# First GCN phase: operand low halves moved from GpSimd to VectorE, and the bound, degree and small-transpose steps rescheduled earlier in the attribute loop

A Trainium2 kernel in raw Bass, reviewed for correctness before it was run.

## The reference

~~~python
import numpy as np
import jax
import jax.numpy as jnp
def _softmax(x, axis=-1):
    return jax.nn.softmax(x, axis=axis)
def _gelu(x):
    return jax.nn.gelu(x, approximate=True)
def _silu(x):
    return jax.nn.silu(x)
def _sigmoid(x):
    return jax.nn.sigmoid(x)
def _layernorm(x, axis=-1, eps=1e-05):
    m = jnp.mean(x, axis=axis, keepdims=True)
    v = jnp.var(x, axis=axis, keepdims=True)
    return (x - m) / jnp.sqrt(v + eps)
def _scatter_add(tgt, idx, src, axis=0):
    return tgt.at[idx].add(src)
def _segment_sum(src, seg, n):
    return jax.ops.segment_sum(src, seg, n)
kernel_name = 'mk_gnn_preln_d2_gnn_r8_f19c20'
def setup_inputs(seed: int=0):
    np.random.seed(seed)
    _w = jnp.asarray
    def _rec_inputs():
        import jax
        import jax.numpy as jnp
        _gk = jax.random.key(seed)
        x = -0.000202 + 1 * jax.random.normal(jax.random.fold_in(_gk, 1), (6250, 128), jnp.float32)
        _s = jax.random.randint(jax.random.fold_in(_gk, 2), (100000,), 0, 6250, jnp.int32)
        _d = jax.random.randint(jax.random.fold_in(_gk, 3), (100000,), 0, 6250, jnp.int32)
        _loop = jnp.arange(6250, dtype=jnp.int32)
        src = jnp.concatenate([_s, _d, _loop])
        dst = jnp.concatenate([_d, _s, _loop])
        _o = jnp.argsort(dst, stable=True)
        src = src[_o]
        dst = dst[_o]
        edge_attr_64 = 0.000189758 + 1.00013 * jax.random.normal(jax.random.fold_in(_gk, 12), (206250, 64), jnp.float32)
        return (x, src, dst, edge_attr_64)
    x, src, dst, edge_attr_64 = _rec_inputs()
    def _L0_gnn_setup():
        import jax, jax.numpy as jnp
        import numpy as np
        N, E, IN, HID = (6250, 200000, 128, 128)
        def _gcn(x, W, b, src, dst, norm):
            h = x @ W
            msg = h[src] * norm[:, None]
            out = jax.ops.segment_sum(msg, dst, num_segments=N)
            return out + b
        key = jax.random.key(seed)
        k0, k1, k2, k3 = jax.random.split(key, 4)
        x = jax.random.normal(k0, (N, IN), dtype=jnp.float32)
        edges = jax.random.randint(k1, (2, E), 0, N, dtype=jnp.int64)
        W1 = jax.random.normal(k2, (IN, HID), dtype=jnp.float32) * (1.0 / np.sqrt(IN))
        b1 = jnp.zeros((HID,), jnp.float32)
        W2 = jax.random.normal(k3, (HID, IN), dtype=jnp.float32) * (1.0 / np.sqrt(HID))
        b2 = jnp.zeros((IN,), jnp.float32)
        return {'x': x, 'edges': edges, 'W1': W1, 'b1': b1, 'W2': W2, 'b2': b2}
    _L0_gnn_all = _L0_gnn_setup()
    _L0_gnn_in = {k: v for k, v in _L0_gnn_all.items() if k in ('W1', 'b1', 'W2', 'b2')}
    del _L0_gnn_all
    def _L1_gnn_setup():
        import jax, jax.numpy as jnp
        import numpy as np
        N_NODES = 6250
        N_EDGES = 100000
        N_GRAPHS = 64
        NEG_SLOPE = 0.01
        def leaky_relu(x):
            return jnp.where(x >= 0, x, NEG_SLOPE * x)
        key = jax.random.key(seed)
        ks = jax.random.split(key, 10)
        x = jax.random.normal(ks[0], (N_NODES, 128), dtype=jnp.float32)
        edge_index = jax.random.randint(ks[1], (2, N_EDGES), 0, N_NODES, dtype=jnp.int64)
        edge_attr = jax.random.normal(ks[2], (N_EDGES, 64), dtype=jnp.float32)
        u = jax.random.normal(ks[3], (N_GRAPHS, 64), dtype=jnp.float32)
        batch = jnp.sort(jax.random.randint(ks[4], (N_NODES,), 0, N_GRAPHS, dtype=jnp.int64))
        s1 = 1.0 / np.sqrt(256)
        w1 = jax.random.uniform(ks[5], (256, 256), jnp.float32, -s1, s1)
        b1 = jnp.zeros((256,), jnp.float32)
        w2 = jax.random.uniform(ks[6], (256, 256), jnp.float32, -s1, s1)
        b2 = jnp.zeros((256,), jnp.float32)
        w3 = jax.random.uniform(ks[7], (256, 128), jnp.float32, -s1, s1)
        b3 = jnp.zeros((128,), jnp.float32)
        return {'x': x, 'edge_index': edge_index, 'edge_attr': edge_attr, 'u': u, 'batch': batch, 'w1': w1, 'b1': b1, 'w2': w2, 'b2': b2, 'w3': w3, 'b3': b3}
    _L1_gnn_all = _L1_gnn_setup()
    _L1_gnn_in = {k: v for k, v in _L1_gnn_all.items() if k in ('u', 'w1', 'b1', 'w2', 'b2', 'w3', 'b3')}
    del _L1_gnn_all
    return {'x': x, 'src': src, 'dst': dst, 'edge_attr_64': edge_attr_64, 'L0_gnn_W1': _L0_gnn_in['W1'], 'L0_gnn_b1': _L0_gnn_in['b1'], 'L0_gnn_W2': _L0_gnn_in['W2'], 'L0_gnn_b2': _L0_gnn_in['b2'], 'L1_gnn_u': _L1_gnn_in['u'], 'L1_gnn_w1': _L1_gnn_in['w1'], 'L1_gnn_b1': _L1_gnn_in['b1'], 'L1_gnn_w2': _L1_gnn_in['w2'], 'L1_gnn_b2': _L1_gnn_in['b2'], 'L1_gnn_w3': _L1_gnn_in['w3'], 'L1_gnn_b3': _L1_gnn_in['b3']}
def reference(x, src, dst, edge_attr_64, L0_gnn_W1, L0_gnn_b1, L0_gnn_W2, L0_gnn_b2, L1_gnn_u, L1_gnn_w1, L1_gnn_b1, L1_gnn_w2, L1_gnn_b2, L1_gnn_w3, L1_gnn_b3):
    import jax
    import jax.numpy as jnp
    def _L0_gnn_ref(x, edges, W1, b1, W2, b2):
        import jax, jax.numpy as jnp
        import numpy as np
        N, E, IN, HID = (6250, 200000, 128, 128)
        def _gcn(x, W, b, src, dst, norm):
            h = x @ W
            msg = h[src] * norm[:, None]
            out = jax.ops.segment_sum(msg, dst, num_segments=N)
            return out + b
        self_loop = jnp.arange(N, dtype=edges.dtype)
        src = jnp.concatenate([edges[0], self_loop])
        dst = jnp.concatenate([edges[1], self_loop])
        deg = jax.ops.segment_sum(jnp.ones_like(dst, dtype=x.dtype), dst, num_segments=N)
        dis = jax.lax.rsqrt(jnp.maximum(deg, 1.0))
        norm = dis[src] * dis[dst]
        h = jax.nn.relu(_gcn(x, W1, b1, src, dst, norm))
        h = jax.nn.relu(_gcn(h, W2, b2, src, dst, norm))
        return (x + h) * 0.5
    def _L1_gnn_ref(x, edge_index, edge_attr, u, batch, w1, b1, w2, b2, w3, b3):
        import jax, jax.numpy as jnp
        import numpy as np
        N_NODES = 6250
        N_EDGES = 100000
        N_GRAPHS = 64
        NEG_SLOPE = 0.01
        def leaky_relu(x):
            return jnp.where(x >= 0, x, NEG_SLOPE * x)
        col = edge_index[1]
        agg = jax.ops.segment_sum(edge_attr, col, num_segments=x.shape[0])
        h = jnp.concatenate([x, agg, u[batch]], axis=1)
        h = leaky_relu(h @ w1 + b1)
        h = leaky_relu(h @ w2 + b2)
        return h @ w3 + b3
    edge_index = jnp.stack([src, dst])
    batch0 = jnp.zeros((6250,), jnp.int32)
    h = jnp.maximum(_layernorm(x, axis=-1), 0.0)
    x = x + _L0_gnn_ref(h, edge_index, L0_gnn_W1, L0_gnn_b1, L0_gnn_W2, L0_gnn_b2)
    h = jnp.maximum(_layernorm(x, axis=-1), 0.0)
    x = x + _L1_gnn_ref(h, edge_index, edge_attr_64, L1_gnn_u, batch0, L1_gnn_w1, L1_gnn_b1, L1_gnn_w2, L1_gnn_b2, L1_gnn_w3, L1_gnn_b3)
    return x
_drawn_inputs = setup_inputs
def setup_inputs(seed=0):
    import zlib
    import numpy as np
    out = dict(_drawn_inputs(seed))
    spreads = {'L0_gnn_b1': (0.0, 0.579),
     'L0_gnn_b2': (0.0, 0.332),
     'L1_gnn_b1': (0.0, 0.652),
     'L1_gnn_b2': (0.0, 0.1),
     'L1_gnn_b3': (0.0, 0.1)}
    factors = {}
    for name, (base, spread) in spreads.items():
        noise = np.random.default_rng([zlib.crc32(name.encode()), seed]).standard_normal(out[name].shape)
        drawn = base * np.exp(spread * noise) if base else spread * noise
        out[name] = jnp.asarray(drawn.astype(out[name].dtype))
    for name, factor in factors.items():
        out[name] = (out[name] * factor).astype(out[name].dtype)
    return out
~~~

## The kernel before

This version passed the check below.

Parts that the change does not touch are left out, as marked.

~~~python
import itertools
from contextlib import ExitStack
import concourse.bass as bass
from concourse import mybir
ALU = mybir.AluOpType
ACT = mybir.ActivationFunctionType
AX = mybir.AxisListType
F32 = mybir.dt.float32
F16 = mybir.dt.float16
I32 = mybir.dt.int32
I16 = mybir.dt.int16
P = 128
N, F = 6250, 128
E = 206250
HI = -(-N // P)
NP = HI * P
TAIL = N - (HI - 1) * P
PN = 2
MV = PN * HI
WP = 4
WN = WP * PN
NW = NP // WN
GW = 8
UW = 4
UP = UW * WP
GU = GW // UW
GN = GW * WN
NG = NW // GW
BG = 7
NB = NG // BG
BN = BG * GN
HG = HI // BG
BP = BN // PN
TP = BP // 2
FETCHES = 2 * NB
AC = 10
AE = P * AC
AT = -(-E // AE)
OVER = AT * AE - E
AH = AT // 2
AW = 44
AQ = 3
AU = 6
AS = 3
AK = 512 // AH
TURNS = AT // (AQ * AU)
UNITS_A = AU * TURNS
BW = 4
RB = 4
CR = 3
GB = 5
SPLIT = [(k, min(GB, HI - k)) for k in range(0, HI, GB)]
EF = 64
HOT = AQ * AC * AW + EF - AW
EC = E // P
ET = E - P * EC
EDGES = ((P, slice(0, EC)), (ET, slice(EC, EC + 1)))
PADC = 2
EP = E + P * PADC
SB = 7
SR = 160
RA = AE // SR
RT = 2 * RA
NSR = RT * AH
SKIP = -(-OVER // SR)
LEAD = SKIP * SR - OVER
FAR = 1e6
ABOVE = 30000.0
CLIP = 1000
SC1 = 4096.0
TOP = 16384.0
EPS = 1e-5
ROUNDS = -(-E // P) + 1
AROUNDS = -(-NP // AW)
assert RA * SR == AE and SKIP < RA and 0 < LEAD < SR and 1024 < NSR <= 1408 and NP < ABOVE
assert OVER % AC == 0 and 0 < OVER < AE and TURNS * AQ * AU == AT and AU % AS == 0
def build(nc, x, src, dst, attr, W1, b1, W2, b2, u, w1, c1, w2, c2, w3, c3, out):
    with ExitStack() as top:
        def sb(name, shape, dt, ctx=top):
            return ctx.enter_context(nc.sbuf_tensor(name, shape, dt))
        def ps(name, shape, ctx):
            return ctx.enter_context(nc.psum_tensor(name, shape, F32))
        def sem(name, ctx=top):
            return ctx.enter_context(nc.semaphore(name))
        def scratch(name, shape, dt):
            return nc.dram_tensor(name, shape, dt, kind="Internal").ap()
# ... lines 87 to 100 left out
        scale2 = sb("scale2", [P, 1], F32)
        inv2 = sb("inv2", [P, 1], F32)
        W1_sb = sb("W1_sb", [P, F], F32)
        agg = sb("agg", [2 * EF, NP + AW], F32)
# ... lines 105 to 130 left out
        def inverse_root(ch, y, root, d, t):
            ch.link(nc.vector.reciprocal(y, root))
            ch.link(nc.vector.tensor_tensor(t, y, y, ALU.mult))
            ch.link(nc.vector.tensor_tensor(t, t, d, ALU.mult))
            ch.link(nc.vector.tensor_scalar(t, t, -0.5, 1.5, ALU.mult, ALU.add))
            ch.link(nc.vector.tensor_tensor(y, y, t, ALU.mult))
        def fetch_codes(pool, start, start_i, ql, indices, fetched, r, i, h):
            nc.gpsimd.tensor_copy(start_i[:, h, :], start[:, bass.ds(i * 4 + 2 * h, 2)]).then_inc(indices, 1)
# ... lines 139 to 143 left out
        def subtract_codes(pool, ql, fetched, relative, r, i, h):
            gate(pool, fetched[h], r * (NB // 2 * 32) + i * 32 + 32)
            nc.gpsimd.tensor_tensor(
                ql[:, h, :, :, 0], ql[:, h, :, :, 0],
                pcode[:, bass.ds(i * 4 + 2 * h, 2)].unsqueeze(2).to_broadcast([TP, 2, P]), ALU.subtract
            ).then_inc(relative, 1)
            gate(pool, relative, (r * NB + i * 2 + h) * 2 + 1)
# ... lines 151 to 156 left out
        TB = 4
        BATCH = [(k, min(TB, HI - k)) for k in range(0, HI, TB)]
# ... lines 159 to 170 left out
        g_all = sb("g_all", [P, HI, 2, F], F16)
        g_hi, g_lo = g_all[:, :, 0, :], g_all[:, :, 1, :]
        operand_ctx = top.enter_context(ExitStack())
        scaled = sb("scaled", [P, 2, GB, F], F32, operand_ctx)
        gap = sb("gap", [P, 6 * F], F32, operand_ctx)
        h = sb("h", [P, HI, F], F32, operand_ctx)
        with ExitStack() as ph:
# ... lines 178 to 213 left out
            ones_p = sb("ones_p", [P, 1], F32, ph)
            norm = sb("norm", [P, 1], F32, ph)
            bound = sb("bound", [P, 1], F32, ph)
            arows = sb("arows", [P, AU, AQ, AC, EF], F32, ph)
            hot = sb("ahot", [P, AS, HOT], F32, ph)
# ... lines 219 to 229 left out
            rank_p = ps("rank_p", [P, 512], ph)
            norm_p = rank_p[:, 0:1]
            fac_p = rank_p[0:HI, P:3 * P].rearrange("q (t p) -> q t p", p=P)
            HEADS = ((0, tp[:, 0, :]), (512, tp[:, 1, :]), (1024, rank_p[:, P:P + NSR - 1024]))
# ... lines 234 to 278 left out
            s_loaded = [sem(f"s_loaded{k}", ph) for k in range(AU)]
            s_hot = sem("s_hot", ph)
            s_summed = sem("s_summed", ph)
            s_turn = sem("s_turn", ph)
            s_moved = sem("s_moved", ph)
            s_square = sem("s_square", ph)
            s_norm_p = sem("s_norm_p", ph)
            s_norm = sem("s_norm", ph)
            s_bound = sem("s_bound", ph)
            s_pstart = sem("s_pstart", ph)
            s_sdis = sem("s_sdis1", ph)
            s_scaled = sem("s_scaled", ph)
            s_hi = sem("s_hi1", ph)
            s_lo = sem("s_lo1", ph)
            s_node = sem("s_node", ph)
            s_loops = sem("s_loops", ph)
            s_most = sem("s_most", ph)
            AFILL = [(t, c, min(AK, AC - c)) for t in range(2) for c in range(0, AC, AK)]
            def attr_rounds(eng):
# ... lines 298 to 301 left out
            def _(sp):
# ... lines 303 to 311 left out
                def load_edges():
                    sp.wait_ge(s_arel, 2)
                    sp.wait_ge(s_heads_p, len(HEADS))
                    for to, of in ((dst_i, dst), (src_i, src)):
                        sp.dma_start(to[:, 0:EC], of[0:P * EC].rearrange("(p c) -> p c", p=P)).then_inc(s_edges, 16)
# ... lines 317 to 319 left out
                def load_unit(r, i, k):
                    n = i * AU + k if r is None else (r * TURNS + i) * AU + k
                    if k == 0 and r is None:
                        at = max(i * (AU * AQ * AE) - OVER, 0)
                    elif k == 0:
                        at = sp.value_load(at_i[0:1, bass.ds(i, 1)], min_val=0, max_val=E - AE)
                    gate(sp, s_summed, n + 1)
# ... lines 327 to 331 left out
                for n in range(UNITS_A):
                    load_unit(None, n // AU, n % AU)
                    if n == AU - 1:
# ... lines 335 to 337 left out
                        sp.dma_start(h[0:TAIL, HI - 1, :], x[(HI - 1) * P:N, :]).then_inc(s_x, 16)
                    elif n == AU + 2:
                        load_edges()
                    elif n == AU + 10:
                        rounds = attr_rounds(sp)
                sp.wait_ge(s_const, 4)
# ... lines 344 to 354 left out
            def _(pool):
# ... lines 356 to 383 left out
                for k in range(HI):
                    if k % SB == 0:
                        pool.wait_ge(s_rows_i, k // SB + 1)
                    if k % SB == 0 and k >= RB * SB:
                        pool.wait_ge(s_recounted, k - (RB - 1) * SB)
                    nc.gpsimd.indirect_dma_start(
                        out=rows[:, k % (RB * SB), :], out_offset=None, in_=dst.rearrange("(r c) -> r c", c=1),
                        in_offset=bass.IndirectOffsetOnAxis(ap=row_i[:, k:k + 1], axis=0)).then_inc(s_rows[k // SB], 16)
                pool.wait_ge(s_bound, 3)
                nc.gpsimd.partition_all_reduce(bound[:, :], bound[:, :], P, bass.bass_isa.ReduceOp.max
                                               ).then_inc(s_bound, 1)
                pool.wait_ge(s_firstT, 1)
                pool.dma_start(first_d.rearrange("(p c) -> p c", p=HI), firstT[:, :]).then_inc(s_first_d, 16)
                pool.wait_ge(s_first_d, 16)
                pool.dma_start(startT[:, :], first_d.rearrange("(k p) -> k p", k=FETCHES)).then_inc(s_startT, 16)
                pool.wait_ge(s_disT, 1)
                pool.dma_start(dis_d.rearrange("(p c) -> p c", p=HI), disT[:, :]).then_inc(s_first_d, 16)
                def low_part(q):
                    k, n = SPLIT[q]
                    pool.wait_ge(s_hi, q + 1)
                    nc.gpsimd.tensor_tensor(g_lo[:, k:k + n, :], scaled[:, q % 2, 0:n, :], g_hi[:, k:k + n, :],
                                            ALU.subtract).then_inc(s_lo, 1)
                for q in range(3):
                    low_part(q)
                pool.wait_ge(s_pstart, 1)
                nc.gpsimd.tensor_copy(start_1[:, :], pstart[:, :]).then_inc(s_start1, 1)
                pool.wait_ge(s_start1, 1)
                pool.wait_ge(s_stored, 48)
                for h in range(2):
                    fetch_codes(pool, start_1, start_i1, ql_1, indices1, fetched1, 0, 0, h)
                low_part(3)
                for h in range(2):
                    subtract_codes(pool, ql_1, fetched1, relative1, 0, 0, h)
                for q in range(4, len(SPLIT)):
                    low_part(q)
                hold_rounds(pool, "pool", s_most)
            @block.vector
            def _(dve):
                ch = Chain(dve, s_dve)
                def make_hot(r, i, k):
                    n = (r * TURNS + i) * AU + k
                    dve.wait_ge(s_summed, n + 4)
                    nc.vector.tensor_tensor(
                        hot[:, k % AS, 0:AQ * AC * AW].rearrange("p (e n) -> p e n", n=AW),
# ... lines 428 to 431 left out
                    n = (r * TURNS + i) * AU + k
                    _, at = nc.values_load_multi_w_load_instructions(
                        base_i[0:1, bass.ds(i * AU + k, 1), 0:AQ].rearrange("a u q -> a (u q)"),
                        engines=[mybir.EngineType.DVE], min_val=0, max_val=NP)
                    dve.wait_ge(s_summed, n + (AU + 1))
                    for q in range(AQ):
                        dve.wait_ge(s_moved, n * AQ + (q + AS * AQ))
                        nc.vector.tensor_tensor(agg[:, bass.ds(at[q], AW)], agg[:, bass.ds(at[q], AW)],
                                                agg_p[:, k % AS, q * EF:q * EF + AW], ALU.add).then_inc(s_moved, 1)
                nc.vector.memset(h[:, HI - 1, :], 0.0).then_inc(s_pad, 1)
                dve.sem_inc(s_moved, AS * AQ)
                dve.wait_ge(s_iota, 1)
                nc.vector.tensor_scalar(below[:, :], rel[:, :], -1.0, None, ALU.is_equal)
                nc.vector.tensor_scalar(corner[:, :], rel[:, :], float(P - 1), None, ALU.is_equal)
                nc.vector.tensor_scalar(ident[:, :], rel[:, :], 0.0, None, ALU.is_equal).then_inc(s_iota, 1)
                ch.step(nc.vector.memset(inv[:, :], 1.0 / SC1))
                dve.wait_ge(s_adst, 64)
                ch.link(nc.vector.tensor_copy(base_q[:, :], adst[:, :, 0]))
                for t in range(2):
                    nc.vector.tensor_scalar(arel[:, t, :], adst[:, t, :], base_q[:, t:t + 1], None, ALU.subtract
                                            ).then_inc(s_arel, 1)
                ch_h = Chain(dve, s_heads_f)
# ... lines 454 to 456 left out
                ch_h.step(nc.vector.tensor_tensor(
                    spread[:, :, :], heads[:, :].unsqueeze(2).to_broadcast([AH, RT, AH]),
                    ident[0:AH, 0:AH].unsqueeze(1).to_broadcast([AH, RT, AH]), ALU.mult))
                dve.wait_ge(s_targets, 3)
                nc.vector.tensor_scalar(tgt[:, :], tgt[:, :], -0.5, None, ALU.add).then_inc(s_halfway, 1)
                dve.wait_ge(s_small_p, 2)
                dve.wait_ge(s_const, 4)
                ch.link(nc.vector.tensor_reduce(mx[:, 1:2], last_p[:, :], AX.X, ALU.max))
                ch.link(nc.vector.tensor_scalar(cap[:, :], cap[:, :], mx[:, 1:2], None, ALU.is_le,
                                                ALU.add, accum_out=rnd[:, :]))
                nc.vector.tensor_copy(rounds_i[:, 1:2], rnd[:, :]).then_inc(s_rounds, 1)
                dve.wait_ge(s_akept, len(AFILL))
                ch.link(nc.vector.memset(relT[0:OVER // AC, 1, :], FAR))
                ch.link(nc.vector.memset(hot[:, :, AQ * AC * AW:HOT], 0.0))
                make_hot(0, 0, 0)
                make_hot(0, 0, 1)
                dve.wait_ge(s_base, 2 * AQ)
                dve.wait_ge(s_const, 5)
                for n in range(UNITS_A):
                    if n + 2 < UNITS_A:
                        make_hot(0, (n + 2) // AU, (n + 2) % AU)
                    add_unit(0, n // AU, n % AU)
                    m = n - 2 * AU
                    if m < 0:
                        continue
                    if m == 0:
                        dve.wait_ge(s_x, 80)
                    if m < HI // SB:
                        for k in range(m * SB, (m + 1) * SB):
                            ch.step(nc.vector.bn_stats(stats[:, k, :], h[:, k, :]))
                    elif m == 7:
                        ch.wait()
                        for k in range(HI):
                            ch.step(nc.vector.bn_aggr(mean_var[:, k, :], stats[:, k, :]))
                        ch.wait()
                        nc.vector.tensor_scalar(var[:, :], mean_var[:, :, 1], EPS, None, ALU.add).then_inc(s_var, 1)
                    elif m == 16:
                        dve.wait_ge(s_root, 1)
                        inverse_root(ch, rstd[:, :], root[:, :], var[:, :], tmp[:, :])
                        nc.vector.scalar_tensor_tensor(out=shift[:, :], in0=mean_var[:, :, 0], scalar=-1.0,
                                                       in1=rstd[:, :], op0=ALU.mult, op1=ALU.mult).then_inc(s_shift, 1)
                    elif m == 9:
                        dve.wait_ge(s_node, 2)
                        ch.step(nc.vector.tensor_scalar(hi_n[:, :, :], node_i[:, :, :], P.bit_length() - 1, None,
# ... lines 501 to 503 left out
                        nc.vector.tensor_tensor(loops[:, :, :, 0], turn_n[:, :, :], hi_n[:, :, :], ALU.add
                                                ).then_inc(s_loops, 1)
                    elif m == 8:
                        dve.wait_ge(s_w, 32)
                        nc.vector.tensor_tensor(square[:, :], W1_sb[:, :], W1_sb[:, :], ALU.mult).then_inc(s_square, 1)
                        nc.vector.memset(ones_p[:, :], 1.0).then_inc(s_square, 1)
                    elif m == 10:
                        dve.wait_ge(s_edges, 64)
                        for n, c in EDGES:
# ... lines 513 to 515 left out
                            ch.step(nc.vector.tensor_scalar(src_i[0:n, c], src_i[0:n, c], P - 1, None, ALU.bitwise_and))
                        ch.wait()
                    elif m == 11:
                        for n, c in EDGES:
                            ch.step(nc.vector.tensor_copy(ql[0:n, c, 1], src_i[0:n, c]))
                            nc.vector.scalar_tensor_tensor(out=ql[0:n, c, 0], in0=dst_i[0:n, c], scalar=float(HI),
                                                           in1=hi_i[0:n, c], op0=ALU.mult, op1=ALU.add
                                                           ).then_inc(s_codes, 1)
                        ch.wait()
                    elif m == 21:
                        dve.wait_ge(s_recounted, HI)
                        ch.link(nc.vector.tensor_scalar(cnt2[:, :], sign2[:, :], 0.5, SR / 2.0, ALU.mult, ALU.add))
                        nc.vector.tensor_tensor(cnt[:, 0:HI], cnt[:, 0:HI], cnt2[:, :], ALU.add).then_inc(s_first, 1)
                    elif m == 23:
                        dve.wait_ge(s_small_p, 4)
                        nc.vector.tensor_copy(next_sb[:, :], next_p[:, :]).then_inc(s_next, 1)
                        dve.wait_ge(s_next, 1)
                        ch.link(nc.vector.tensor_tensor(deg[:, :], next_sb[:, :], cnt[:, 0:HI], ALU.subtract))
                        nc.vector.tensor_scalar(deg[:, :], deg[:, :], 1.0, 1.0, ALU.add, ALU.max).then_inc(s_var, 1)
                    elif m == 24:
                        dve.wait_ge(s_var, 2)
                        dve.wait_ge(s_root, 2)
                        inverse_root(ch, dis[:, :], droot[:, :], deg[:, :], dtmp[:, :])
                        dve.sem_inc(s_dis, 1)
                        ch.link(nc.vector.tensor_scalar(sdis[:, :], dis[:, :], SC1, None, ALU.mult))
                        nc.vector.tensor_tensor(slope[:, :], rstd[:, :], sdis[:, :], ALU.mult).then_inc(s_sdis, 1)
                        nc.vector.tensor_tensor(offset[:, :], shift[:, :], sdis[:, :], ALU.mult).then_inc(s_sdis, 1)
                    elif m == 25:
                        dve.wait_ge(s_small_p, 6)
                        nc.vector.tensor_copy(firstT[:, :], firstT_p[:, :]).then_inc(s_firstT, 1)
                        dve.wait_ge(s_firstT, 1)
                        ch.link(nc.vector.tensor_tensor(pairT[:, :], nextT_p[:, PN - 1:P:PN], firstT[:, 0:P:PN],
                                                        ALU.subtract))
                        nc.vector.tensor_reduce(mxT[:, :], pairT[:, :], AX.X, ALU.max).then_inc(s_mxT, 1)
                    elif m == 27:
                        dve.wait_ge(s_small_p, 7)
                        nc.vector.tensor_copy(disT[:, :], disT_p[:, :]).then_inc(s_disT, 1)
                    elif m == 28:
                        dve.wait_ge(s_small_p, 8)
                        ch.link(nc.vector.tensor_reduce(mx[:, 0:1], mx_p[:, :], AX.X, ALU.max))
                        ch.link(nc.vector.tensor_scalar(mx[:, 0:1], mx[:, 0:1], float(P - 1 + PN), None, ALU.add))
                        ch.link(nc.vector.tensor_copy(most_i[:, :], mx[:, 0:1]))
                        nc.vector.tensor_scalar(rounds_i[:, 0:1], most_i[:, :], P.bit_length() - 1, None,
                                                ALU.logical_shift_right).then_inc(s_most, 1)
                    elif m == 30:
                        dve.wait_ge(s_small_p, 9)
                        nc.vector.tensor_copy(pstart[:, :], start_p[:, :]).then_inc(s_pstart, 1)
                    elif m == 22:
                        dve.wait_ge(s_norm, 1)
                        ch_b = Chain(dve, s_bound)
                        ch_b.link(nc.vector.tensor_scalar(bound[:, :], b1_sb[:, :], -1.0, None, ALU.mult))
                        ch_b.link(nc.vector.tensor_tensor(bound[:, :], bound[:, :], b1_sb[:, :], ALU.max))
                        ch_b.link(nc.vector.scalar_tensor_tensor(out=bound[:, :], in0=norm[:, :], scalar=float(F) ** 0.5,
                                                                 in1=bound[:, :], op0=ALU.mult, op1=ALU.add))
                    elif m == 31:
                        dve.wait_ge(s_bound, 4)
                        ch_b.n = 4
                        ch_b.link(nc.vector.tensor_scalar(inv2[:, :], bound[:, :], 1.0 / TOP, 1e-30, ALU.mult, ALU.max))
                        nc.vector.reciprocal(scale2[:, :], inv2[:, :])
                    elif m == 36:
                        rounds = attr_rounds(dve)
                        hold_rounds(dve, "dve", s_most)
                with dve.If(rounds > 1):
                    with dve.Fori(1, rounds) as r:
                        nc.vector.tensor_scalar(iota_w[:, :], iota_w[:, :], float(AW), None, ALU.add).then_inc(s_turn, 1)
                        nc.vector.tensor_scalar(base_i[:, :, 0:AQ], base_i[:, :, 0:AQ], AW, NP, ALU.add, ALU.min
                                                ).then_inc(s_turn, 1)
# ... lines 583 to 592 left out
            def _(act):
# ... lines 594 to 631 left out
                act.wait_ge(s_targets, 3)
                act.wait_ge(s_heads_b, len(HEADS))
                for b in range(HI // SB):
                    count_rows(b)
# ... lines 636 to 640 left out
                              ql[:, 0:EC, :].rearrange("p c t -> p (c t)")).then_inc(s_stored, 16)
                with nc.allow_non_contiguous_dma(reason="the last edges, one per partition"):
                    act.dma_start(ql_d[P * EC:E, :].rearrange("(p c) t -> p (c t)", c=1),
                                  ql[0:ET, EC, :]).then_inc(s_stored, 16)
                act.dma_start(ql_d[E:EP, :].rearrange("(p c) t -> p (c t)", p=P), qlpad[:, :]
                              ).then_inc(s_stored, 16)
                recount_rows(HI // SB - 2)
                act.wait_ge(s_var, 1)
                nc.scalar.activation(root[:, :], var[:, :], ACT.Sqrt).then_inc(s_root, 1)
                act.wait_ge(s_fac_p, 2)
                nc.scalar.copy(facT[:, :, :], fac_p[:, :, :]).then_inc(s_facT, 1)
                act.wait_ge(s_facT, 1)
                act.dma_start(fac_d.rearrange("t (c p) -> c t p", p=P), facT[:, :, :]).then_inc(s_fac_d, 16)
                recount_rows(HI // SB - 1)
                act.wait_ge(s_norm_p, 1)
                nc.scalar.activation(norm[:, :], norm_p[:, :], ACT.Sqrt).then_inc(s_norm, 1)
                act.wait_ge(s_var, 2)
                nc.scalar.activation(droot[:, :], deg[:, :], ACT.Sqrt).then_inc(s_root, 1)
                def scale(q):
                    k, n = SPLIT[q]
                    if q >= 2:
                        act.wait_ge(s_lo, q - 1)
                    for c in range(n):
                        ins = nc.scalar.activation(scaled[:, q % 2, c, :], h[:, k + c, :], ACT.Relu,
                                                   bias=offset[:, k + c:k + c + 1], scale=slope[:, k + c:k + c + 1])
                    ins.then_inc(s_scaled, 1)
                    act.wait_ge(s_scaled, q + 1)
                    nc.scalar.copy(g_hi[:, k:k + n, :], scaled[:, q % 2, 0:n, :]).then_inc(s_hi, 1)
                act.wait_ge(s_stored, 48)
                act.wait_ge(s_sdis, 2)
                for q in range(len(SPLIT)):
                    scale(q)
                hold_rounds(act, "act", s_most)
            @block.tensor
            def _(pe):
# ... lines 676 to 702 left out
                pe.wait_ge(s_heads_f, 4)
                pe.wait_ge(s_akept, len(AFILL))
                for a, to in HEADS:
                    n = min(512, NSR - a)
                    nc.tensor.matmul(to[:, 0:n], ones[:, :], spread[:, :, :].rearrange("q r m -> q (r m)")[:, a:a + n],
                                     start=True, stop=True).then_inc(s_heads_p, 1)
                for n in range(UNITS_A):
                    sum_unit(0, n // AU, n % AU)
                    m = n - 2 * AU
                    if m == 9:
                        pe.wait_ge(s_square, 2)
                        pe.wait_ge(s_heads_b, len(HEADS))
                        nc.tensor.matmul(norm_p[:, :], square[:, :], ones_p[:, :], start=True, stop=True
                                         ).then_inc(s_norm_p, 1)
                    elif m == 10:
                        rounds = attr_rounds(pe)
                    elif m == 18:
                        pe.wait_ge(s_shift, 1)
                        for k, of in enumerate((rstd, shift)):
                            nc.tensor.transpose(fac_p[:, k, :], of[:, :], ident[:, :]).then_inc(s_fac_p, 1)
                    elif m == 22:
                        pe.wait_ge(s_first, 1)
                        nc.tensor.matmul(next_p[:, :], below[:, :], cnt[:, 0:HI], start=True, stop=False)
                        nc.tensor.matmul(next_p[:, :], corner[:, :], cnt[:, 1:HI + 1], start=False, stop=True
                                         ).then_inc(s_small_p, 2)
                        nc.tensor.transpose(firstT_p[:, :], cnt[:, 0:HI], ident[:, :]).then_inc(s_small_p, 1)
                    elif m == 24:
                        pe.wait_ge(s_next, 1)
                        nc.tensor.transpose(nextT_p[:, :], next_sb[:, :], ident[:, :]).then_inc(s_small_p, 1)
                    elif m == 26:
                        pe.wait_ge(s_dis, 1)
                        pe.wait_ge(s_mxT, 1)
                        nc.tensor.transpose(disT_p[:, :], dis[:, :], ident[:, :]).then_inc(s_small_p, 1)
                        nc.tensor.transpose(mx_p[:, :], mxT[:, :], ident[0:HI, 0:HI]).then_inc(s_small_p, 1)
                    elif m == 29:
                        pe.wait_ge(s_startT, 16)
                        pe.wait_ge(s_disT, 1)
                        nc.tensor.transpose(start_p[:, :], startT[:, 0:TP * PN:PN], ident[0:FETCHES, 0:FETCHES]
                                            ).then_inc(s_small_p, 1)
                hold_rounds(pe, "pe", s_most)
                with pe.If(rounds > 1):
                    with pe.Fori(1, rounds) as r:
                        with pe.Fori(0, TURNS) as i:
                            for k in range(AU):
                                sum_unit(r, i, k)
                pe.wait_ge(s_norm_p, 1)
        operand_ctx.close()
        GP, GN4 = BN // 4, 4
        TURN = [NB - 2, NB - 1] + list(range(NB - 2))
        DONE = [BN * b // P for b in range(NB + 1)]
        UNITS = BG * GU
        WINDOWS = BG * GW
        M1, M2 = w1.shape[1] // P, w2.shape[1] // P
        assert M1 == M2 and DONE[NB] == HI
        KU = F + EF
        HALVES = [(range(i, i + GN4 // 2), slice(i * GP, (i + GN4 // 2) * GP)) for i in range(0, GN4, GN4 // 2)]
        SLOPE = 0.01
        AFTER = (5, 9, 26, 29, 36, 43, 46)
# ... lines 761 to 805 left out
        with ExitStack() as ph:
# ... lines 807 to 870 left out
            CHAIN = 16 + 3 * GN4
            W_LOADS = 12
            VECTORS = 3
# ... lines 874 to 877 left out
            class Rounds:
# ... lines 879 to 894 left out
                def gpsimd(self, pool, rounds):
                    def fetch(r, i, h):
                        gate(pool, self.turned, r * NB + i * 2 + (h + 1))
                        fetch_codes(pool, start_1, start_i1, ql_1, self.indices, self.fetched, r, i, h)
                    def subtract(r, i, h):
                        subtract_codes(pool, ql_1, self.fetched, self.relative, r, i, h)
                    def next_round(r):
# ... lines 902 to 904 left out
                    if self.layer == 1:
                        with pool.Fori(0, rounds) as r:
                            with pool.Fori(0, NB // 2 - 1) as i:
                                for h in range(2):
                                    fetch(r, i + 1, h)
                                    subtract(r, i + 1, h)
                            next_round(r)
                            for h in range(2):
                                fetch(r + 1, 0, h)
                                subtract(r + 1, 0, h)
                    else:
                        nc.gpsimd.tensor_copy(start_1[:, :], pstart[:, :]).then_inc(self.s_start, 1)
                        gate(pool, self.s_start, 1)
                        with pool.Fori(0, rounds) as r:
                            fetch(r, 0, 0)
                            with pool.Fori(0, NB // 2 - 1) as i:
                                fetch(r, i, 1)
                                subtract(r, i, 0)
                                fetch(r, i + 1, 0)
                                subtract(r, i, 1)
                            fetch(r, NB // 2 - 1, 1)
                            for h in range(2):
                                subtract(r, NB // 2 - 1, h)
                            next_round(r)
                def vector(self, dve, rounds, sums):
# ... lines 930 to 1119 left out
            def _(pool):
                def add_half(e):
                    h = e % 2
                    pool.wait_ge(small_ready[h], 16 * (e // 2 + 1) + (16 if h else 0))
                    for k in range(GN4):
                        g = TURN[e] * GN4 + k
                        ins = nc.gpsimd.tensor_scalar(out=h0[:, h, k, :], in0=xt[0:GP, h, k, :],
                                                      scalar1=fac[:, 0, g:g + 1], scalar2=fac[:, 1, g:g + 1],
                                                      op0=ALU.mult, op1=ALU.add)
                    ins.then_inc(h_normed, 1)
                    pool.wait_ge(h_normed, e + 1)
                    nc.gpsimd.tensor_scalar(out=h0[:, h, :, :], in0=h0[:, h, :, :], scalar1=0.0, scalar2=0.5,
                                            op0=ALU.max, op1=ALU.mult).then_inc(h_halved, 1)
                    pool.wait_ge(h_halved, e + 1)
                    nc.gpsimd.tensor_tensor(out=xt[0:GP, h, :, :], in0=xt[0:GP, h, :, :], in1=h0[:, h, :, :], op=ALU.add
# ... lines 1135 to 1172 left out
                with pool.Else():
# ... lines 1174 to 1177 left out
                    for b in range(2, NB):
# ... lines 1179 to 1190 left out
                        nc.gpsimd.tensor_tensor(
                            ql_1[:, h, :, 0:P - PN, 0], ql_1[:, h, :, 0:P - PN, 0],
                            pcode[:, b * 2:b * 2 + 2].unsqueeze(2).to_broadcast([TP, 2, P - PN]), ALU.subtract
                        ).then_inc(relative1, 1)
                        pool.wait_ge(relative1, b * 2 + 1)
# ... lines 1196 to 1200 left out
            def _(dve):
                def vectors():
                    nc.vector.tensor_scalar(scale_own[:, :], dis[:, :], inv[:, 0:1], None, ALU.mult).then_inc(s_ident, 1)
                    nc.vector.tensor_scalar(scale_next[:, :], dis[:, :], scale2[:, 0:1], None, ALU.mult
                                            ).then_inc(s_ident, 1)
                def small_vectors():
                    dve.wait_ge(s_small, 1)
                    dve.wait_ge(s_w, 16 * W_LOADS)
                    nc.vector.tensor_tensor(c1_sb[:, :], c1_sb[:, :], lin_p[:, 0, 0:M1], ALU.add).then_inc(s_c1, 1)
                    nc.vector.tensor_scalar(scale_out[0:GP, :], lin_p[0:GP, 1, 0:NB * 4], inv2[0:GP, 0:1], 0.5,
                                            ALU.mult, ALU.mult).then_inc(s_c1, 1)
                    nc.vector.tensor_scalar(b2_row[:, :], b2_row[:, :], 0.5, None, ALU.mult).then_inc(s_c1, 1)
                    nc.vector.tensor_copy(fac[:, :, :], lin_p[0:GP, 2:4, 0:NB * 4]).then_inc(s_c1, 1)
                def add_bias(t):
# ... lines 1215 to 1220 left out
                    for k in range(DONE[t + 1] - c):
                        ins = nc.vector.scalar_tensor_tensor(
                            out=uv[:, t % 2, k, :], in0=lin_p[:, k, :], scalar=scale_own[:, c + k:c + k + 1],
                            in1=b1_row[:, :], op0=ALU.mult, op1=ALU.add)
                    ins.then_inc(u_ready, 1)
                def low(t):
                    c, n = DONE[t], DONE[t + 1] - DONE[t]
                    dve.wait_ge(hi_ready, t + 1)
                    nc.vector.tensor_tensor(g2[:, c:c + n, 1, :], uv[:, t % 2, 0:n, :], g2[:, c:c + n, 0, :],
                                            ALU.subtract).then_inc(lo_ready, 1)
                def join(e):
                    b, h = TURN[e], e % 2
# ... lines 1233 to 1251 left out
                def finish(e):
# ... lines 1253 to 1262 left out
                    for k in range(GN4):
                        ins = nc.vector.scalar_tensor_tensor(
                            out=hl[0:GP, k, :], in0=lin_p[0:GP, k, :], scalar=scale_out[0:GP, b * 4 + k:b * 4 + k + 1],
                            in1=b2_row[0:GP, :], op0=ALU.mult, op1=ALU.add).then_inc(t_ready, 1)
                    dve.wait_ge(t_ready, (e + 1) * GN4)
                    dve.wait_ge(xh_ready, e + 1)
# ... lines 1269 to 1357 left out
            def _(act):
# ... lines 1359 to 1379 left out
                def keep_own(sums, n):
                    for i, (k, m) in enumerate(BATCH):
                        act.wait_ge(own_done, n * len(BATCH) + i + 1)
                        nc.scalar.copy(sums[:, k * P:(k + m) * P], dense_p[:, i % 2, 0:m * P]).then_inc(own_kept, 1)
                def take(e):
# ... lines 1385 to 1405 left out
                def finish(e):
                    h = e % 2
                    act.wait_ge(var_ready, e + 1)
                    nc.scalar.activation(root[0:GP, :], var[0:GP, :], ACT.Sqrt).then_inc(root_ready, 1)
                    act.wait_ge(shift_ready, e + 1)
                    if e == NB - 1:
# ... lines 1412 to 1469 left out
            def _(pe):
# ... lines 1471 to 1520 left out
                def sum_own(g, n):
                    for i, (k, m) in enumerate(BATCH):
                        if n * len(BATCH) + i >= 2:
                            pe.wait_ge(own_kept, n * len(BATCH) + i - 1)
                        for c in range(m):
                            for s in range(2):
# ... lines 1527 to 1695 left out
_INS = ['x', 'src', 'dst', 'edge_attr_64', 'L0_gnn_W1', 'L0_gnn_b1', 'L0_gnn_W2', 'L0_gnn_b2', 'L1_gnn_u',
        'L1_gnn_w1', 'L1_gnn_b1', 'L1_gnn_w2', 'L1_gnn_b2', 'L1_gnn_w3', 'L1_gnn_b3']
def kernel(**inputs):
# ... lines 1699 to 1704 left out
    for name in _INS:
        a = _np.ascontiguousarray(inputs[name])
        arrays[f"in_{name}_dram"] = a
        args.append(nc.dram_tensor(f"in_{name}_dram", a.shape, _mybir.dt.from_np(a.dtype), kind="ExternalInput").ap())
    out = nc.dram_tensor("out_0_dram", (6250, 128), _mybir.dt.float32, kind="ExternalOutput").ap()
# ... lines 1710 to 1713 left out
~~~

## The change

The change takes the ten `low_part` subtractions off the GpSimd queue and spreads them over VectorE iterations `m` = 24 to 33, so that GpSimd can reach its start-table and code fetches sooner. GpSimd takes over the tiny `inv2` computation after its `partition_all_reduce`, signalled by a new semaphore `s_inv2`. The degree, transpose and start steps on VectorE and TensorE move two units earlier. The ScalarE square root of the weight norm moves ahead of the factor copy, so that the bound is ready by `m == 17`.

~~~diff
--- before.py
+++ after.py
@@ -284,8 +284,9 @@
             s_square = sem("s_square", ph)
             s_norm_p = sem("s_norm_p", ph)
             s_norm = sem("s_norm", ph)
             s_bound = sem("s_bound", ph)
+            s_inv2 = sem("s_inv2", ph)
             s_pstart = sem("s_pstart", ph)
             s_sdis = sem("s_sdis1", ph)
             s_scaled = sem("s_scaled", ph)
             s_hi = sem("s_hi1", ph)
@@ -391,32 +392,25 @@
                         in_offset=bass.IndirectOffsetOnAxis(ap=row_i[:, k:k + 1], axis=0)).then_inc(s_rows[k // SB], 16)
                 pool.wait_ge(s_bound, 3)
                 nc.gpsimd.partition_all_reduce(bound[:, :], bound[:, :], P, bass.bass_isa.ReduceOp.max
                                                ).then_inc(s_bound, 1)
+                pool.wait_ge(s_bound, 4)
+                nc.gpsimd.tensor_scalar(inv2[:, :], bound[:, :], 1.0 / TOP, 1e-30, ALU.mult, ALU.max
+                                        ).then_inc(s_inv2, 1)
                 pool.wait_ge(s_firstT, 1)
                 pool.dma_start(first_d.rearrange("(p c) -> p c", p=HI), firstT[:, :]).then_inc(s_first_d, 16)
                 pool.wait_ge(s_first_d, 16)
                 pool.dma_start(startT[:, :], first_d.rearrange("(k p) -> k p", k=FETCHES)).then_inc(s_startT, 16)
                 pool.wait_ge(s_disT, 1)
                 pool.dma_start(dis_d.rearrange("(p c) -> p c", p=HI), disT[:, :]).then_inc(s_first_d, 16)
-                def low_part(q):
-                    k, n = SPLIT[q]
-                    pool.wait_ge(s_hi, q + 1)
-                    nc.gpsimd.tensor_tensor(g_lo[:, k:k + n, :], scaled[:, q % 2, 0:n, :], g_hi[:, k:k + n, :],
-                                            ALU.subtract).then_inc(s_lo, 1)
-                for q in range(3):
-                    low_part(q)
                 pool.wait_ge(s_pstart, 1)
                 nc.gpsimd.tensor_copy(start_1[:, :], pstart[:, :]).then_inc(s_start1, 1)
                 pool.wait_ge(s_start1, 1)
                 pool.wait_ge(s_stored, 48)
                 for h in range(2):
                     fetch_codes(pool, start_1, start_i1, ql_1, indices1, fetched1, 0, 0, h)
-                low_part(3)
                 for h in range(2):
                     subtract_codes(pool, ql_1, fetched1, relative1, 0, 0, h)
-                for q in range(4, len(SPLIT)):
-                    low_part(q)
                 hold_rounds(pool, "pool", s_most)
             @block.vector
             def _(dve):
                 ch = Chain(dve, s_dve)
@@ -437,8 +431,13 @@
                     for q in range(AQ):
                         dve.wait_ge(s_moved, n * AQ + (q + AS * AQ))
                         nc.vector.tensor_tensor(agg[:, bass.ds(at[q], AW)], agg[:, bass.ds(at[q], AW)],
                                                 agg_p[:, k % AS, q * EF:q * EF + AW], ALU.add).then_inc(s_moved, 1)
+                def low_part(q):
+                    k, n = SPLIT[q]
+                    dve.wait_ge(s_hi, q + 1)
+                    nc.vector.tensor_tensor(g_lo[:, k:k + n, :], scaled[:, q % 2, 0:n, :], g_hi[:, k:k + n, :],
+                                            ALU.subtract).then_inc(s_lo, 1)
                 nc.vector.memset(h[:, HI - 1, :], 0.0).then_inc(s_pad, 1)
                 dve.sem_inc(s_moved, AS * AQ)
                 dve.wait_ge(s_iota, 1)
                 nc.vector.tensor_scalar(below[:, :], rel[:, :], -1.0, None, ALU.is_equal)
@@ -478,8 +477,10 @@
                     add_unit(0, n // AU, n % AU)
                     m = n - 2 * AU
                     if m < 0:
                         continue
+                    if 24 <= m < 24 + len(SPLIT):
+                        low_part(m - 24)
                     if m == 0:
                         dve.wait_ge(s_x, 80)
                     if m < HI // SB:
                         for k in range(m * SB, (m + 1) * SB):
@@ -521,57 +522,55 @@
                             nc.vector.scalar_tensor_tensor(out=ql[0:n, c, 0], in0=dst_i[0:n, c], scalar=float(HI),
                                                            in1=hi_i[0:n, c], op0=ALU.mult, op1=ALU.add
                                                            ).then_inc(s_codes, 1)
                         ch.wait()
-                    elif m == 21:
+                    elif m == 19:
                         dve.wait_ge(s_recounted, HI)
                         ch.link(nc.vector.tensor_scalar(cnt2[:, :], sign2[:, :], 0.5, SR / 2.0, ALU.mult, ALU.add))
                         nc.vector.tensor_tensor(cnt[:, 0:HI], cnt[:, 0:HI], cnt2[:, :], ALU.add).then_inc(s_first, 1)
-                    elif m == 23:
+                    elif m == 21:
                         dve.wait_ge(s_small_p, 4)
                         nc.vector.tensor_copy(next_sb[:, :], next_p[:, :]).then_inc(s_next, 1)
                         dve.wait_ge(s_next, 1)
                         ch.link(nc.vector.tensor_tensor(deg[:, :], next_sb[:, :], cnt[:, 0:HI], ALU.subtract))
                         nc.vector.tensor_scalar(deg[:, :], deg[:, :], 1.0, 1.0, ALU.add, ALU.max).then_inc(s_var, 1)
-                    elif m == 24:
+                    elif m == 22:
                         dve.wait_ge(s_var, 2)
                         dve.wait_ge(s_root, 2)
                         inverse_root(ch, dis[:, :], droot[:, :], deg[:, :], dtmp[:, :])
                         dve.sem_inc(s_dis, 1)
                         ch.link(nc.vector.tensor_scalar(sdis[:, :], dis[:, :], SC1, None, ALU.mult))
                         nc.vector.tensor_tensor(slope[:, :], rstd[:, :], sdis[:, :], ALU.mult).then_inc(s_sdis, 1)
                         nc.vector.tensor_tensor(offset[:, :], shift[:, :], sdis[:, :], ALU.mult).then_inc(s_sdis, 1)
-                    elif m == 25:
+                    elif m == 23:
                         dve.wait_ge(s_small_p, 6)
                         nc.vector.tensor_copy(firstT[:, :], firstT_p[:, :]).then_inc(s_firstT, 1)
                         dve.wait_ge(s_firstT, 1)
                         ch.link(nc.vector.tensor_tensor(pairT[:, :], nextT_p[:, PN - 1:P:PN], firstT[:, 0:P:PN],
                                                         ALU.subtract))
                         nc.vector.tensor_reduce(mxT[:, :], pairT[:, :], AX.X, ALU.max).then_inc(s_mxT, 1)
-                    elif m == 27:
+                    elif m == 25:
                         dve.wait_ge(s_small_p, 7)
                         nc.vector.tensor_copy(disT[:, :], disT_p[:, :]).then_inc(s_disT, 1)
-                    elif m == 28:
+                    elif m == 26:
                         dve.wait_ge(s_small_p, 8)
                         ch.link(nc.vector.tensor_reduce(mx[:, 0:1], mx_p[:, :], AX.X, ALU.max))
                         ch.link(nc.vector.tensor_scalar(mx[:, 0:1], mx[:, 0:1], float(P - 1 + PN), None, ALU.add))
                         ch.link(nc.vector.tensor_copy(most_i[:, :], mx[:, 0:1]))
                         nc.vector.tensor_scalar(rounds_i[:, 0:1], most_i[:, :], P.bit_length() - 1, None,
                                                 ALU.logical_shift_right).then_inc(s_most, 1)
-                    elif m == 30:
+                    elif m == 28:
                         dve.wait_ge(s_small_p, 9)
                         nc.vector.tensor_copy(pstart[:, :], start_p[:, :]).then_inc(s_pstart, 1)
-                    elif m == 22:
+                    elif m == 17:
                         dve.wait_ge(s_norm, 1)
                         ch_b = Chain(dve, s_bound)
                         ch_b.link(nc.vector.tensor_scalar(bound[:, :], b1_sb[:, :], -1.0, None, ALU.mult))
                         ch_b.link(nc.vector.tensor_tensor(bound[:, :], bound[:, :], b1_sb[:, :], ALU.max))
                         ch_b.link(nc.vector.scalar_tensor_tensor(out=bound[:, :], in0=norm[:, :], scalar=float(F) ** 0.5,
                                                                  in1=bound[:, :], op0=ALU.mult, op1=ALU.add))
-                    elif m == 31:
-                        dve.wait_ge(s_bound, 4)
-                        ch_b.n = 4
-                        ch_b.link(nc.vector.tensor_scalar(inv2[:, :], bound[:, :], 1.0 / TOP, 1e-30, ALU.mult, ALU.max))
+                    elif m == 30:
+                        dve.wait_ge(s_inv2, 1)
                         nc.vector.reciprocal(scale2[:, :], inv2[:, :])
                     elif m == 36:
                         rounds = attr_rounds(dve)
                         hold_rounds(dve, "dve", s_most)
@@ -646,15 +645,15 @@
                               ).then_inc(s_stored, 16)
                 recount_rows(HI // SB - 2)
                 act.wait_ge(s_var, 1)
                 nc.scalar.activation(root[:, :], var[:, :], ACT.Sqrt).then_inc(s_root, 1)
+                act.wait_ge(s_norm_p, 1)
+                nc.scalar.activation(norm[:, :], norm_p[:, :], ACT.Sqrt).then_inc(s_norm, 1)
                 act.wait_ge(s_fac_p, 2)
                 nc.scalar.copy(facT[:, :, :], fac_p[:, :, :]).then_inc(s_facT, 1)
                 act.wait_ge(s_facT, 1)
                 act.dma_start(fac_d.rearrange("t (c p) -> c t p", p=P), facT[:, :, :]).then_inc(s_fac_d, 16)
                 recount_rows(HI // SB - 1)
-                act.wait_ge(s_norm_p, 1)
-                nc.scalar.activation(norm[:, :], norm_p[:, :], ACT.Sqrt).then_inc(s_norm, 1)
                 act.wait_ge(s_var, 2)
                 nc.scalar.activation(droot[:, :], deg[:, :], ACT.Sqrt).then_inc(s_root, 1)
                 def scale(q):
                     k, n = SPLIT[q]
@@ -719,23 +718,23 @@
                     elif m == 18:
                         pe.wait_ge(s_shift, 1)
                         for k, of in enumerate((rstd, shift)):
                             nc.tensor.transpose(fac_p[:, k, :], of[:, :], ident[:, :]).then_inc(s_fac_p, 1)
-                    elif m == 22:
+                    elif m == 20:
                         pe.wait_ge(s_first, 1)
                         nc.tensor.matmul(next_p[:, :], below[:, :], cnt[:, 0:HI], start=True, stop=False)
                         nc.tensor.matmul(next_p[:, :], corner[:, :], cnt[:, 1:HI + 1], start=False, stop=True
                                          ).then_inc(s_small_p, 2)
                         nc.tensor.transpose(firstT_p[:, :], cnt[:, 0:HI], ident[:, :]).then_inc(s_small_p, 1)
-                    elif m == 24:
+                    elif m == 22:
                         pe.wait_ge(s_next, 1)
                         nc.tensor.transpose(nextT_p[:, :], next_sb[:, :], ident[:, :]).then_inc(s_small_p, 1)
-                    elif m == 26:
+                    elif m == 24:
                         pe.wait_ge(s_dis, 1)
                         pe.wait_ge(s_mxT, 1)
                         nc.tensor.transpose(disT_p[:, :], dis[:, :], ident[:, :]).then_inc(s_small_p, 1)
                         nc.tensor.transpose(mx_p[:, :], mxT[:, :], ident[0:HI, 0:HI]).then_inc(s_small_p, 1)
-                    elif m == 29:
+                    elif m == 27:
                         pe.wait_ge(s_startT, 16)
                         pe.wait_ge(s_disT, 1)
                         nc.tensor.transpose(start_p[:, :], startT[:, 0:TP * PN:PN], ident[0:FETCHES, 0:FETCHES]
                                             ).then_inc(s_small_p, 1)
~~~

## The check

The check is the build for the chip, then a run in the instruction-level simulator with its race detector on. The run must end, and the outputs must be finite and agree with the reference within bounds. The ways it can end:

A. it passes
B. a data race: two accesses to the same memory (SBUF, PSUM or DRAM) that nothing orders, a PSUM bank conflict among them
C. a semaphore race: a wait that different increments can meet, or an increment or clear that is not ordered with a wait and can change what the wait sees
D. deadlock or hang: instructions wait on each other for ever, whether the build finds the cycle, the simulator stops, or the run times out
E. NaN or inf turns up in an output or on the way
F. wrong values: finite, but they differ from the reference by more than the check allows
G. a read of memory that was never written or still holds another tile's data, or an access out of bounds
H. the build refuses the kernel: no space, an operand or instruction that the hardware rules do not allow, or a check of the builder such as low-precision accumulation
I. the chip stops the program with an error

## The review, before the run

**Geometry.** `UNITS_A` is 54, so `m` runs from -12 to 41. `SPLIT` has 10 entries, so `low_part` runs at `m` 24..33, before the `m == 36` hold. All VectorE branch numbers (7, 8, 9, 10, 11, 16, 17, 19, 21, 22, 23, 25, 26, 28, 30, 36) are distinct, and so are those of TensorE (9, 10, 18, 20, 22, 24, 27). The inner `for n, c in EDGES` shadows `n` only after `m` is set.

**`scaled`, `g_hi`, `g_lo`.** ScalarE writes `scaled`, waits for `s_scaled`, then copies to `g_hi` with `s_hi`. VectorE waits `s_hi >= q + 1`. Reuse of `scaled[:, q % 2]` waits `s_lo >= q - 1`, so `low_part(q - 2)` is done. `s_lo` has one incrementing engine. This is safe.

**Progress of that loop.** `low_part(0)` at `m == 24` needs `scale(0)`, which needs `s_sdis` 2 from `m == 22` and the stores. No later VectorE step is required. `scale(2)` needs only `s_lo` 1. There is no cycle.

**`bound`, `inv2`, `scale2`.** Three VectorE links bring `s_bound` to 3, and the all-reduce makes it 4. GpSimd waits for 4 before it reads `bound`. VectorE waits `s_inv2` 1 before `reciprocal`. The old fifth increment has no waiter left. GpSimd already uses two-op `tensor_scalar` elsewhere. This is safe.

**Small PSUM chain.** `s_small_p` still runs 4, 5, 6, 7, 8, 9. `s_first` (VectorE 19) precedes TensorE 20, and `s_next` (21) precedes 22. `s_dis` (22) and `s_mxT` (23) precede 24. `s_startT` and `s_disT` (25) precede 27, which feeds VectorE 28. Each producer comes at least one unit before its consumer. GpSimd issues the `startT` load before it waits for `s_disT`. No deadlock was found.

**The `rank_p` bank.** This place deserves the least trust. `rank_p` is `[P, 512]` fp32, exactly one 2 KiB bank. It holds `norm_p = rank_p[:, 0:1]` and `fac_p = rank_p[0:HI, P:3 * P]`. Their columns differ, but they share the bank and the first two partition quadrants.

The Trainium skill's page "PSUM — Partial Sum Buffer" says that engines must be kept apart per bank and quadrant, and that disjoint columns still collide.

Before the change, ScalarE read `norm_p` after `act.wait_ge(s_fac_p, 2)`. Both TensorE transposes into the bank were therefore complete. Now the read follows only `act.wait_ge(s_norm_p, 1)`, which the `m == 9` matmul satisfies.

TensorE writes `fac_p` at `m == 18` after `pe.wait_ge(s_shift, 1)`. `s_shift` follows VectorE's `s_root >= 1` at `m == 16`. `s_root` comes from the `root` activation, which ScalarE issues before the `norm` activation. That chain therefore says nothing about `norm`.

The only signal after the read and ahead of ScalarE's `s_fac_p` wait is `s_norm`, and VectorE waits for it at `m == 17`, unit 29. TensorE's unit 30 needs the hot tile that VectorE made at the start of unit 28, and accumulator space freed at unit 27. Both precede the `s_norm` wait, so neither carries it. `s_fac_p` orders the later `facT` copy, not the moved read.

In time the order probably holds, since one short activation races six VectorE instructions, five of them chained. Nothing enforces it. The code elsewhere respects the bank: `pe.wait_ge(s_heads_b, len(HEADS))` guards the `norm_p` matmul although the heads occupy other columns. Having TensorE wait `s_norm` before the `fac_p` transposes would close the gap.

**Numerics and space.** The subtraction has the same operands and output dtype on VectorE, and both inputs start at partition 0. The bound formula is unchanged. One extra semaphore and no new SBUF are needed.

The remaining doubt is whether the detector judges PSUM by bank and ordering, or only by bytes or real overlap.

A 0.31, B 0.58, C 0.03, D 0.04, E 0.005, F 0.01, G 0.01, H 0.01, I 0.005

Forecast: B

## The result

The version failed with a data race.

~~~text
PsumBankConflict: PSUM bank conflict (core 0): PE WRITE(rank_p) and the earlier Activation READ(rank_p) both use PSUM bank 7, partitions 0-31, and nothing orders them: the earlier instruction is Activation instruction #125 and engine PE is only synchronized with Activation instructions through #124. Two engines may not access one 2048-byte PSUM bank within the same 32-partition quadrant at the same time, reads included and whether or not their bytes overlap (here partitions 0-127 on Activation and 0-48 on PE): the bank is one single-ported RAM per partition and the hardware does not arbitrate. On trn2 the NEFF runs to completion and NRT reports TRAINIUM_NC_ERROR_TYPE_PSUM_COLLISION (NRT_EXEC_COMPLETED_WITH_ERR, code 1004), a colliding read can return corrupted data and a colliding Activation or DVE write is mostly dropped; measured for every pairing of a PE write, an Activation read or write and a DVE read or write in one block, clean across quadrants and across banks. Order the two with a semaphore wait, or put them on different banks. (neuron-cc's scheduler fences such pairs, in a pass concourse does not run; Tile serializes the accesses to each PSUM bank.)
Prior Instruction I-4248 : ACT Activation wait:S[s_norm_p]>=1 out=[dt.float32@norm_set:[[1, 128], [1, 1]]] in=[dt.float32@rank_p_set:[[512, 128], [1, 1]], 0, 1, 0] func=ActivationFunctionType.Sqrt  update:S[s_norm]++1
Current Instruction I-5528 :  PE Matmult wait:S[s_shift]>=1 out=[dt.float32@rank_p_set+128:[[512, 49], [1, 128]]] in=[dt.float32@ident_set:[[128, 128], [1, 128]], dt.float32@rstd_x_set:[[49, 128], [1, 49]]] start_tensor_calc=True stop_tensor_calc=True is_transpose=True tile_size=(128, 64) tile_position=(0, 0)  update:S[s_fac_p]++1
~~~

## The repair

A later version passed the same check. Against the failing version:

~~~diff
--- before.py
+++ after.py
@@ -711,18 +711,19 @@
                     if m == 9:
                         pe.wait_ge(s_square, 2)
                         pe.wait_ge(s_heads_b, len(HEADS))
                         nc.tensor.matmul(norm_p[:, :], square[:, :], ones_p[:, :], start=True, stop=True
                                          ).then_inc(s_norm_p, 1)
                     elif m == 10:
                         rounds = attr_rounds(pe)
                     elif m == 18:
                         pe.wait_ge(s_shift, 1)
+                        pe.wait_ge(s_norm, 1)
                         for k, of in enumerate((rstd, shift)):
                             nc.tensor.transpose(fac_p[:, k, :], of[:, :], ident[:, :]).then_inc(s_fac_p, 1)
                     elif m == 20:
                         pe.wait_ge(s_first, 1)
                         nc.tensor.matmul(next_p[:, :], below[:, :], cnt[:, 0:HI], start=True, stop=False)
                         nc.tensor.matmul(next_p[:, :], corner[:, :], cnt[:, 1:HI + 1], start=False, stop=True
                                          ).then_inc(s_small_p, 2)
                         nc.tensor.transpose(firstT_p[:, :], cnt[:, 0:HI], ident[:, :]).then_inc(s_small_p, 1)
                     elif m == 22:
~~~

## Why

**Two regions, one bank.** `rank_p = ps("rank_p", [P, 512], ph)` holds 512 fp32 values per partition, which is 2048 bytes, one whole PSUM bank. Several results live in it, among them the third piece of `HEADS`; two unrelated ones matter here. `norm_p = rank_p[:, 0:1]` is column 0 on all 128 partitions. `fac_p` is columns 128 to 383 on the first `HI` = 49 partitions. Their columns are disjoint, but both use the quadrant of partitions 0-31, the one the message names.

**The old order.** In the version before, ScalarE ran `act.wait_ge(s_fac_p, 2)`, copied `facT`, and only later took the square root of `norm_p`. Both TensorE transposes into `fac_p` increment `s_fac_p`. The read of `norm_p` therefore came after those writes, by a wait that looked as if it belonged only to the `facT` copy.

**What the change removed.** The change moves `act.wait_ge(s_norm_p, 1)` and the `norm` activation above `act.wait_ge(s_fac_p, 2)`. Of TensorE's writes to these two regions, the read of `norm_p` now waits only for the `m == 9` matmul that produced it. The one wait in TensorE's `m == 18` branch, ahead of the transposes, is still `pe.wait_ge(s_shift, 1)`. The read should now precede the transposes, and no line says so.

**Why `s_shift` does not help.** VectorE raises `s_shift` at `m == 16`, after `dve.wait_ge(s_root, 1)`. The first `s_root` increment is the `root` activation, which ScalarE issues just before the `norm` activation. Waiting on `s_shift` thus covers ScalarE through `root` and stops one instruction short.

This fits the message: the earlier instruction is Activation instruction #125, and PE "is only synchronized with Activation instructions through #124". That #124 is `root` is read from the code order; the message does not name it.

The only signal raised by the read is `s_norm`. VectorE waits for it at `m == 17`, after it has already raised `s_shift`, so that wait is not behind the signal TensorE takes.

**Matching the two instructions.** The prior instruction waits `s_norm_p`, reads `rank_p` and updates `s_norm`, which is the moved activation. The current one writes `rank_p_set+128` on 49 partitions and reads `rstd`. That is the first of the two transposes, `k` = 0 in the loop over `(rstd, shift)`.

**The repair.** It is one line: `pe.wait_ge(s_norm, 1)` before the transposes at `m == 18`. `s_norm` is incremented by the reading activation itself, so its completion now precedes both writes into the bank. This is a cure, because it adds the missing order and leaves the check as it was.

It adds no cycle in the lines shown. The `norm` activation needs `s_norm_p`, which TensorE raises at `m == 9`, earlier in its own code, and it no longer stands behind `s_fac_p`. The repaired version passed the check, so the run agrees.

The repair leaves the rest of the change as it was: the moved `low_part`, the GpSimd `inv2` with `s_inv2`, and the shifted `m` numbers. None of those lines is part of this fault.

**Not settled.** No run shows whether the read and the write would overlap in time. Putting `norm_p` in a different bank, or moving the activation back below the `s_fac_p` wait, would also order or separate the pair; the first was not run.

## On a chip

The fault could do harm on a chip if the two accesses overlap in time: the Trainium skill's page "PSUM — Partial Sum Buffer" says that the hardware does not arbitrate, that the run ends with error 1004, and that a colliding read can return wrong data, disjoint columns included. By the code such a value would enter `norm`, then `bound` and `inv2`. Whether the overlap ever happens with these timings is shown by nothing here.

## The review in hindsight

The review named the fault, the bank and the letter. What decided it was comparing what the `norm` activation waited for before and after its move: `s_fac_p` had been ordering it against TensorE, and only `s_norm_p` was left. It then followed `s_shift` back through `s_root` and saw that the chain ends at `root`, one activation too early, which is the gap the message reports as #124 against #125. It also proposed the wait on `s_norm` before the transposes, which is the repair.

Its remaining doubt was whether the detector judges by bank or by bytes. The message answers that: the pair conflicts "whether or not their bytes overlap". The remark that "In time the order probably holds" was neither confirmed nor refuted by the run.

## What to carry to other kernels

When an instruction is moved above a wait, list every access that the wait was ordering, not only the one it was written for. For PSUM, do this by bank and 32-partition quadrant: small results packed into separate columns of one bank still need an order between engines, and reads count. When a semaphore chain seems to cover an instruction, trace it back to the exact instruction that increments it; here it ended one activation before the read.
